# A change to a kernel

A Trainium2 kernel in raw Bass. Each change is traced through the code before it is run; then its result is given, and at the end why.

## The inputs

From the reference program:

~~~python
kernel_name = 'mk_macaron_d2_jaxref_r4_62ea2a'
~~~

The reference program's inputs, by name, type and shape:

~~~text
L0_attn_x: float32 [2, 2048, 256]
L0_attn_Wq: float32 [256, 256]
L0_attn_Wk: float32 [256, 256]
L0_attn_Wv: float32 [256, 256]
L0_attn_Wo: float32 [256, 256]
L0_ffn_gate_w: float32 [2, 256]
L0_ffn_w1: float32 [2, 256, 1024]
L0_ffn_b1: float32 [2, 1024]
L0_ffn_w2: float32 [2, 1024, 256]
L0_ffn_b2: float32 [2, 256]
L0_ffn_sw1: float32 [256, 1024]
L0_ffn_sb1: float32 [1024]
L0_ffn_sw2: float32 [1024, 256]
L0_ffn_sb2: float32 [256]
L1_attn_W_qkv: float32 [256, 256]
L1_attn_W_o: float32 [256, 256]
L1_ffn_w_gate: float32 [704, 256]
L1_ffn_w_up: float32 [704, 256]
L1_ffn_w_down: float32 [256, 704]
~~~

## The kernel

This version passes the check below. Parts that the changes do not touch are left out, as marked.

~~~python
from contextlib import ExitStack
import concourse.bass as bass
from concourse import mybir
F32 = mybir.dt.float32
F32R = mybir.dt.float32r
BF16 = mybir.dt.bfloat16
I32 = mybir.dt.int32
ALU = mybir.AluOpType
ACT = mybir.ActivationFunctionType
AX = mybir.AxisListType
P = 128
LN_EPS = 1e-5
CLIP = 1e-6
QB = 16
FP4_MAX = 6.0
SCALE_FLOOR = 1e-12
class Lanes:
    def __init__(self, nc, ctx):
        self.nc = nc
        self.names = ("tensor", "vector", "scalar", "gpsimd", "sync")
        self.sem = {n: ctx.enter_context(nc.semaphore(f"{n}_done")) for n in self.names}
        self.value = {}
        self.met = {n: {} for n in self.names}
        self.queue = {n: [] for n in self.names}
    def bump(self, sem, by):
        key = id(sem)
        self.value[key] = self.value.get(key, 0) + by
        return sem, self.value[key]
# ... lines 29 to 42 left out
    def do(self, lane, make, after=(), signal=True):
        waits = self.waits(lane, after)
        token = self.bump(self.sem[lane], 1) if signal else None
        self.queue[lane].append((waits, make, self.sem[lane] if signal else None, 1))
        return token
    def pe(self, make, after=(), signal=False):
        return self.do("tensor", make, after, signal)
    def dve(self, make, after=()):
        return self.do("vector", make, after)
    def act(self, make, after=()):
        return self.do("scalar", make, after)
    def pool(self, make, after=()):
        return self.do("gpsimd", make, after)
    def dma(self, sem, out, in_, after=(), lane="sync"):
        waits = self.waits(lane, after)
        token = self.bump(sem, 16)
        self.queue[lane].append((waits, lambda e: e.dma_start(out, in_), sem, 16))
        return token
    def run(self):
        queue, self.queue = self.queue, {n: [] for n in self.names}
        def emit(engine, items):
            for waits, make, sem, by in items:
                for s, v in waits:
                    engine.wait_ge(s, v)
                made = make(engine)
                if sem is not None:
                    made.then_inc(sem, by)
        with self.nc.Block() as block:
            for name in self.names:
                if queue[name]:
                    lane = {"tensor": block.tensor, "vector": block.vector, "scalar": block.scalar,
                                    "gpsimd": block.gpsimd, "sync": block.sync}[name]
                    lane(lambda engine, items=queue[name]: emit(engine, items))
class Slots:
    def __init__(self, buffers):
        self.buffers = list(buffers)
        self.readers = [[] for _ in self.buffers]
        self.turn = 0
    def take(self):
        i = self.turn % len(self.buffers)
        self.turn += 1
        free, self.readers[i] = self.readers[i], []
        return self.buffers[i], free, self.readers[i]
def build_program(nc, A):
    x_in = A["L0_attn_x"]
    nb, L, D = x_in.shape
    T = nb * L // P
    TB = L // P
    KD = D // P
    NE = A["L0_ffn_w1"].shape[0] + 1
# ... lines 93 to 97 left out
    NH = 16
    DH = D // NH
    GT = 4
    G = T // GT
    GW = GT * P
    HPP = P // DH
    assert D == KD * P and KD == 2 and DH == 16 and L % GW == 0 and NE == 3
    with ExitStack() as ctx:
        ln = Lanes(nc, ctx)
        def sb(name, shape, dt=F32, scope=ctx):
            return scope.enter_context(nc.sbuf_tensor(name, shape, dt))
        def sem(name):
            return ctx.enter_context(nc.semaphore(name))
        psum = ctx.enter_context(nc.psum_tensor("psum", [P, 8, 512], F32))
# ... lines 112 to 128 left out
        def tile_stats(t, after):
            a = ln.dve(lambda e: e.bn_stats(stats[:, t, :], x[:, t, :]), after)
            stats_ready[t] = ln.dve(lambda e: e.bn_aggr(mv[:, t, :], stats[:, t, :]), [a])
        def inverse_std(t0, n):
            a = ln.act(lambda e: e.activation(std[:, t0:t0 + n], mv[:, t0:t0 + n, 1], ACT.Sqrt, bias=eps[:, 0:1]),
                       [eps_ready] + stats_ready[t0:t0 + n])
            return ln.dve(lambda e: e.reciprocal(rstd[:, t0:t0 + n], std[:, t0:t0 + n]), [a])
        def normalise(t, out, after):
            return ln.dve(lambda e: e.tensor_scalar(out, x[:, t, :], mv[:, t, 0:1], rstd[:, t:t + 1],
                                                    ALU.subtract, ALU.mult), after)
# ... lines 139 to 149 left out
        INV_MAX = 1.0 / FP4_MAX
        BELOW = 1.0 - 2.0 ** -24
        EXPONENT = 0x7F800000
        MAGIC = 1.5 * 2.0 ** 22
        def quantise(*args):
            steps = quantise_steps(*args)
            while True:
                try:
                    next(steps)
                except StopIteration as end:
                    return end.value
# ... lines 161 to 164 left out
            def blocks(ap):
                return ap.rearrange("p (k j) -> p k j", j=QB)
            def spread(ap):
                return ap.unsqueeze(2).to_broadcast([np_, nbk, QB])
# ... lines 169 to 232 left out
            def down_half(o, q):
                for c in range(C1):
                    n = P if c < C1 - 1 else R1
                    ps, free, readers = PS.take()
                    tr = ln.pe(lambda e, n=n, c=c, ps=ps: e.transpose(ps[0:n, 0:P], dnq[:, c * P:c * P + n],
                                                                      ident[:]), [q] + free, signal=True)
                    readers.append(ln.act(lambda e, n=n, c=c, ps=ps: e.activation(
                        wdT[0:n, c, o * P:(o + 1) * P], ps[0:n, 0:P], ACT.Copy), [tr]))
                    yield
                dnq_free[:] = [tr]
# ... lines 243 to 251 left out
        def ffn0(tag):
            with ExitStack() as scope:
# ... lines 254 to 260 left out
                XN = Slots([sb(f"xn{tag}{i}", [P, D], scope=scope) for i in range(2)])
                XT = Slots([[sb(f"xT{p}{tag}{i}", [P, KD, GW], F32R, scope) for p in ("hi", "lo")]
                            for i in range(2)])
                MK = Slots([sb(f"mask{tag}", [P, NE - 1, GW], scope=scope)])
                HB = Slots([sb(f"hid{tag}{i}", [P, GW], scope=scope) for i in range(2)])
                HS = Slots([[sb(f"hid{p}{tag}{i}", [P, GW], F32R, scope) for p in ("hi", "lo")] for i in range(3)])
                RAW = Slots([sb(f"raw{tag}{i}", [P, GW], scope=scope) for i in range(2)])
                HP = Slots([psum[:, i, :] for i in range(3)])
                TP = Slots([psum[:, 3, :]])
                OP = Slots([psum[:, 4:6, :], psum[:, 6:8, :]])
                s_raw = [sem(f"w_raw{tag}{i}") for i in range(2)]
                def staged(rows, n, src):
                    raw, free, readers = RAW.take()
                    i = (RAW.turn - 1) % 2
                    return raw, ln.dma(s_raw[i], raw[0:rows, 0:n], src, free), readers
# ... lines 276 to 312 left out
                def split_weights(ex):
                    a1 = (A["L0_ffn_sw1"] if ex == 0 else A["L0_ffn_w1"][ex - 1]).rearrange("(k p) h -> p k h", p=P)
                    a2 = (A["L0_ffn_sw2"] if ex == 0 else A["L0_ffn_w2"][ex - 1]).rearrange("(c p) d -> p c d", p=P)
                    for j in range(H0 // GW):
                        for k in range(KD):
                            yield from one_split(a1[:, k, j * GW:(j + 1) * GW],
                                                 [w[:, ex, k, j * GW:(j + 1) * GW] for w in w1], w1_ready, (ex, j))
                    for c in range(0, C0, 2):
                        yield from one_split(a2[:, c:c + 2, :],
                                             [w[:, ex, c:c + 2, :].rearrange("p c d -> p (c d)") for w in w2],
                                             w2_ready, (ex, c // 2))
                def one_split(src, dst, ready, key):
                    raw, free, readers = RAW.take()
                    i = (RAW.turn - 1) % 2
                    out = raw[:] if len(src.shape) == 2 else raw[:].rearrange("p (c d) -> p c d", d=D)
                    got = ln.dma(s_raw[i], out, src, free)
                    hi, lo = dst
                    a = ln.pool(lambda e: e.tensor_copy(hi, raw[:]), [got])
                    ready[key] = ln.pool(lambda e: e.tensor_tensor(lo, raw[:], hi.bitcast(F32), ALU.subtract), [a])
                    readers.append(ready[key])
                    yield
# ... lines 334 to 369 left out
                def gate(g):
                    s = state[g]
                    ps, pfree, preaders = HP.take()
                    product(ps, [(tuple(w[:, k, :] for w in gate_w), tuple(xt[:, k, :] for xt in s["xt"]))
                                 for k in range(KD)], [s["ready"], gate_ready] + pfree)
                    mk, mfree, s["mask_readers"] = MK.take()
                    a = ln.dve(lambda e: e.tensor_scalar(mk[:, 0, :], ps, 0.0, None, ALU.is_le), [last[0]] + mfree)
                    b = ln.dve(lambda e: e.tensor_scalar(mk[:, 1, :], ps, 0.0, None, ALU.is_gt))
                    preaders.append(b)
                    s["mask"], s["mask_ready"] = mk, b
                last = [None]
                def product(ps, pairs, after):
                    n = len(pairs)
                    for k, ((ahi, alo), (bhi, blo)) in enumerate(pairs):
                        for j, (a, b) in enumerate(((ahi, bhi), (ahi, blo), (alo, bhi))):
                            last[0] = ln.pe(lambda e, a=a, b=b, k=k, j=j: e.matmul(
                                ps, a, b, start=(k == j == 0), stop=(k == n - 1 and j == 2)), after,
                                signal=(k == n - 1 and j == 2))
                def finish(g, ps, done, preaders):
                    for j in range(GT // 2):
                        t = g * GT + 2 * j
                        pair = x[:, t:t + 2, :].rearrange("p t d -> p (t d)")
                        u = ln.dve(lambda e, j=j, pair=pair: e.scalar_tensor_tensor(
                            out=pair, in0=ps[:, j, :], scalar=0.5, in1=pair, op0=ALU.mult, op1=ALU.add),
                            [done, state[g]["bias"]])
                        for i in range(2):
                            x_ready[t + i] = u
                            tile_stats(t + i, [u])
                    preaders.append(u)
# ... lines 399 to 404 left out
                    def make_low(at):
                        ex, c, hs, low_part, readers = pending[at]
                        pending[at] = (ex, c, hs, low_part(), readers)
# ... lines 408 to 441 left out
                        def low_part():
                            b = ln.dve(lambda e: e.tensor_tensor(lo[:], hid[:], hi[:].bitcast(F32), ALU.subtract),
                                       [a])
                            hreaders.append(b)
                            return b
# ... lines 447 to 481 left out
        def attn0():
            with ExitStack() as scope:
# ... lines 484 to 496 left out
                def ring(name, shape, n):
                    return Slots([sb(f"{name}{i}", shape, scope=scope) for i in range(n)])
                XN, XT = ring("axn", [P, D], 2), ring("axT", [P, D], 2)
                MN, QK = ring("amn", [P, 2, 2 * D], 1), ring("aqk", [P, 2 * D], 4)
                VW = 32
                V, QT = ring("av", [P, NH * V1 + VW - V1], 4), ring("aqT", [P, 2 * KD, P], 3)
                QE, AT = ring("aqe", [P, KD, HPP, P], 2), ring("aat", [P, NH, P], 2)
                ST, DN = ring("ast", [P, KD, HPP, VW], 2), ring("adn", [P, 2, NH], 2)
                OS = ring("aos", [P, 4 * P], 2)
                AO, AOT = ring("aao", [P, D], 2), ring("aaoT", [P, D], 2)
                WRAW = ring("awraw", [P, KD, D], 2)
# ... lines 508 to 513 left out
                MISC = Slots([psum[:, 0, :]])
                PQK = Slots([psum[:, 1, :]])
                PV = Slots([psum[:, 2, :]])
                PQT = Slots([psum[:, 3, :]])
                PAT = Slots([psum[:, 4, :], psum[:, 5, :]])
                PO = Slots([psum[:, 6, :]])
# ... lines 520 to 525 left out
                def later():
                    yield from turn_attention_weights(["L1_attn_W_qkv", "L1_attn_W_o"], [wqkv1T[:], wo1T[:]],
                                                      WRAW, MISC)
                    yield from quantise_swiglu_weights(scope, MISC)
                C = [{} for _ in range(T)]
                kv_state = {"sum": None}
                def s0_normalise(t, f):
                    f["xn"], free, f["xn_r"] = XN.take()
                    f["xn_ok"] = normalise(t, f["xn"][:], [r, x_ready[t]] + free)
                def s1_turn(t, f):
                    ps, pfree, preaders = MISC.take()
                    xn = f["xn"]
                    for k in range(KD):
                        m = ln.pe(lambda e, k=k: e.transpose(ps[:, k * P:(k + 1) * P], xn[:, k * P:(k + 1) * P],
                                                             ident[:]), [f["xn_ok"]] + pfree, signal=(k == KD - 1))
                    f["xn_r"].append(m)
                    xt, tfree, f["xt_r"] = XT.take()
                    f["xt"] = xt
                    f["xt_ok"] = ln.act(lambda e: e.activation(xt[:], ps[:, 0:D], ACT.Copy), [m] + tfree)
                    preaders.append(f["xt_ok"])
# ... lines 546 to 568 left out
                    def elu():
                        f["qk_ok"] = c = ln.dve(lambda e: e.scalar_tensor_tensor(
                            out=qk[:], in0=pa, scalar=0.0, in1=mn[:, 1, :], op0=ALU.max, op1=ALU.add), [b] + qfree)
                        areaders.append(c)
                        mreaders.append(c)
# ... lines 574 to 611 left out
                def s5_before(t, f):
                    st, sfree, f["st_r"] = ST.take()
                    f["st"] = st
                    if t % TB == 0:
                        f["st_ok"] = ln.dve(lambda e: e.memset(st[:], 0.0), sfree + [szero])
                    else:
                        f["st_ok"] = ln.dve(lambda e: e.tensor_tensor(
                            st[:, :, :, 0:V1],
                            kv.rearrange("p k (h e) -> p k h e", h=HPP),
                            hmask[:, :, 0:V1].unsqueeze(1).to_broadcast([P, KD, HPP, V1]), ALU.mult),
                            [kv_state["sum"], hz, szero] + sfree)
                def s5_running_sum(t, f):
                    qk, v = f["qk"], f["v"]
                    for k in range(KD):
                        m = ln.pe(lambda e, k=k: e.matmul(
                            kv[:, k, :], qk[:, D + k * P:D + (k + 1) * P],
                            v[:, k * HPP * V1:(k + 1) * HPP * V1],
                            start=(t % TB == 0 and k == 0), stop=(t % TB == TB - 1), skip_group_check=True),
                            [f["st_ok"], f["v_ok"]], signal=(k == KD - 1))
                    kv_state["sum"] = m
                    f["qk_r"].append(m)
                def s5_product(t, f):
                    qt, st, at, v = f["qt"], f["st"], f["at"], f["v"]
                    po, pofree, poreaders = PO.take()
                    for q in range(NH // 4):
                        k, h0 = q * 4 // HPP, q * 4 % HPP
                        m = ln.pe(lambda e, q=q, k=k, h0=h0: e.matmul(
                            po[:, q * P:(q + 1) * P], st[:, k, h0:h0 + 4, :].rearrange("p h e -> p (h e)"),
                            qt[:, k, :], start=(q == 0), stop=False, skip_group_check=True),
                            [f["st_ok"]] + pofree, signal=(q == NH // 4 - 1))
                    f["st_r"].append(m)
                    f["qt_r"].append(m)
                    for h in range(NH):
                        r0 = h % 4 * VW
                        m = ln.pe(lambda e, h=h, r0=r0: e.matmul(
                            po[r0:r0 + VW, h // 4 * P:(h // 4 + 1) * P], v[:, h * V1:h * V1 + VW], at[:, h, :],
                            start=False, stop=(h // 4 == NH // 4 - 1), skip_group_check=True,
                            tile_position=(0, r0)), [f["at_ok"], vzero], signal=(h == NH - 1))
                    f["at_r"].append(m)
                    f["v_r"].append(m)
# ... lines 652 to 655 left out
                def s6_divide(t, f):
                    os = f["os"]
                    pt, ptfree, ptreaders = PQT.take()
                    for q in range(NH // 4):
                        m = ln.pe(lambda e, q=q: e.transpose(pt[:, q * P:(q + 1) * P], os[:, q * P:(q + 1) * P],
                                                             ident[:]), [f["os_ok"]] + ptfree,
                                  signal=(q == NH // 4 - 1))
                    f["os_r"].append(m)
                    def divide():
                        dn, dfree, dreaders = DN.take()
                        pov = pt.rearrange("p (h e) -> p h e", h=NH)
                        b = ln.dve(lambda e: e.tensor_scalar(dn[:, 0, :], pov[:, :, DH], CLIP, None, ALU.max),
                                   [m] + dfree)
                        b = ln.dve(lambda e: e.reciprocal(dn[:, 1, :], dn[:, 0, :]), [b])
                        ao, aofree, f["ao_r"] = AO.take()
                        b = ln.dve(lambda e: e.tensor_tensor(
                            ao[:].rearrange("p (h e) -> p h e", h=NH), pov[:, :, 0:DH],
                            dn[:, 1, :].unsqueeze(2).to_broadcast([P, NH, DH]), ALU.mult), [b] + aofree)
                        ptreaders.append(b)
                        dreaders.append(b)
                        f["ao"], f["ao_ok"] = ao, b
                    return divide
                def s7_turn(t, f):
                    ao = f["ao"]
                    ps, pfree, preaders = MISC.take()
                    for k in range(KD):
                        m = ln.pe(lambda e, k=k: e.transpose(ps[:, k * P:(k + 1) * P], ao[:, k * P:(k + 1) * P],
                                                             ident[:]), [f["ao_ok"]] + pfree, signal=(k == KD - 1))
                    f["ao_r"].append(m)
                    aot, tfree, f["aot_r"] = AOT.take()
                    f["aot"] = aot
                    f["aot_ok"] = ln.act(lambda e: e.activation(aot[:], ps[:, 0:D], ACT.Copy), [m] + tfree)
                    preaders.append(f["aot_ok"])
# ... lines 689 to 696 left out
                    def residual():
                        u = ln.dve(lambda e: e.tensor_tensor(x[:, t, :], pv[:, 0:D], x[:, t, :], ALU.add), [m])
                        vreaders.append(u)
                        x_ready[t] = u
                        tile_stats(t, [u])
                    return residual
                def at(n, stage):
                    return stage(n, C[n]) if 0 <= n < T else None
                weights = later()
                at(0, s5_before)
                for n in range(T + 8):
# ... lines 708 to 714 left out
                    at(n - 7, s7_turn)
                    scores = at(n - 4, s4_scores) or iter(())
                    next(scores, None)
                    next(scores, None)
                    at(n - 1, s1_turn)
                    divide = at(n - 6, s6_divide)
                    if n > 8:
                        next(weights, None)
                    elu = at(n - 2, s2_project)
                    if divide:
# ... lines 725 to 727 left out
                    if n > 7:
                        next(weights, None)
                    for _ in scores:
                        pass
# ... lines 732 to 736 left out
        def ffn1(tag, store):
            with ExitStack() as scope:
                XN = Slots([sb(f"fxn{tag}{i}", [P, D], scope=scope) for i in range(2)])
                XQ = Slots([sb(f"fxq{tag}{i}", [P, D], scope=scope) for i in range(4)])
                XT = Slots([sb(f"fxT{tag}{i}", [P, D], scope=scope) for i in range(2)])
                SG = Slots([sb(f"fsg{tag}{i}", [P, H1], scope=scope) for i in range(2)])
                HB = Slots([sb(f"fh{tag}{i}", [P, H1], scope=scope) for i in range(2)])
                HQ = Slots([sb(f"fhq{tag}{i}", [P, H1], scope=scope) for i in range(3)])
                HT = Slots([sb(f"fhT{tag}{i}", [P, C1, P], scope=scope) for i in range(2)])
                TMP = Slots([{"b": sb(f"fqb{tag}{i}", [P, 3, H1 // QB], scope=scope),
                              "y": sb(f"fqy{tag}{i}", [P, 3, H1], scope=scope)} for i in range(2)])
                TMX = Slots([{"b": sb(f"fxb{tag}{i}", [P, 3, D // QB], scope=scope),
                              "y": sb(f"fxy{tag}{i}", [P, 3, D], scope=scope)} for i in range(2)])
                PG = Slots([psum[:, 0:2, :]])
                PU = Slots([psum[:, 2:4, :]])
                PX = Slots([psum[:, 4, :]])
                PH = Slots([psum[:, 5:7, :]])
                PO = Slots([psum[:, 7, :]])
                HW = H1 // 2
                r = inverse_std(0, T)
                xq_of, xt_of, gate_of, h_of, hq_of, ht_of = ({} for _ in range(6))
                def halves(ap):
                    return ap.rearrange("p (j n) -> p j n", j=2)
                def quantise_x(t):
                    xn, xfree, xreaders = XN.take()
                    n = normalise(t, xn[:], [r, x_ready[t]] + xfree)
                    yield
                    tmp, tmfree, tmreaders = TMX.take()
                    xq, qfree, qreaders = XQ.take()
                    q = yield from quantise_steps(xn[:], D, P, tmp, xq[:], [n] + qfree, tmfree)
                    xreaders.append(q)
                    tmreaders.append(q)
                    xq_of[t] = (xq, q, qreaders)
                def turn_x(t):
                    xq, q, qreaders = xq_of.pop(t)
                    ps, pfree, preaders = PX.take()
                    for k in range(KD):
                        m = ln.pe(lambda e, k=k: e.transpose(ps[:, k * P:(k + 1) * P], xq[:, k * P:(k + 1) * P],
                                                             ident[:]), [q] + pfree, signal=(k == KD - 1))
                    qreaders.append(m)
                    xt, tfree, treaders = XT.take()
                    c = ln.act(lambda e: e.activation(xt[:], ps[:, 0:D], ACT.Copy), [m] + tfree)
                    preaders.append(c)
                    xt_of[t] = (xt, c, treaders)
                def product(t, ring, w):
                    xt, c, treaders = xt_of[t]
                    pg, gfree, greaders = ring.take()
                    for j in range(2):
                        for k in range(KD):
                            m = ln.pe(lambda e, j=j, k=k: e.matmul(
                                pg[:, j, 0:HW], xt[:, k * P:(k + 1) * P], w[:, k, j * HW:(j + 1) * HW],
                                start=(k == 0), stop=(k == KD - 1)), [c] + gfree,
                                signal=(j == 1 and k == KD - 1))
                    treaders.append(m)
                    return pg, m, greaders
                def silu(t, pg, m, greaders):
                    sg, sfree, sreaders = SG.take()
                    a = ln.act(lambda e: e.activation(halves(sg[:]), pg[:, :, 0:HW], ACT.Silu), [m] + sfree)
                    greaders.append(a)
                    gate_of[t] = (sg, a, sreaders)
                def hidden(t, pu, m, ureaders):
                    sg, a, sreaders = gate_of.pop(t)
                    h, hfree, hreaders = HB.take()
                    b = ln.dve(lambda e: e.tensor_tensor(halves(h[:]), pu[:, :, 0:HW], halves(sg[:]), ALU.mult),
                               [a, m] + hfree)
                    ureaders.append(b)
                    sreaders.append(b)
                    h_of[t] = (h, b, hreaders)
                def quantise_h(t):
                    h, b, hreaders = h_of.pop(t)
                    tmp, tmfree, tmreaders = TMP.take()
                    hq, hqfree, hqreaders = HQ.take()
                    q = yield from quantise_steps(h[:], H1, P, tmp, hq[:], [b] + hqfree, tmfree)
                    hreaders.append(q)
                    tmreaders.append(q)
                    hq_of[t] = (hq, q, hqreaders)
                def turn_h(t):
# ... lines 814 to 816 left out
                    for c in range(C1):
                        n = P if c < C1 - 1 else R1
                        m = ln.pe(lambda e, c=c, n=n: e.transpose(phf[0:n, c * P:(c + 1) * P],
                                                                  hq[:, c * P:c * P + n], ident[:]),
# ... lines 821 to 829 left out
                def down(t):
                    ht, a, treaders = ht_of.pop(t)
                    po, ofree, oreaders = PO.take()
                    for c in range(C1):
                        n = P if c < C1 - 1 else R1
                        m = ln.pe(lambda e, c=c, n=n: e.matmul(po[:, 0:D], ht[0:n, c, :], wdT[0:n, c, :],
                                                               start=(c == 0), stop=(c == C1 - 1)), [a] + ofree,
                                  signal=(c == C1 - 1))
                    treaders.append(m)
                    return po, m, oreaders
                def residual(t, po, m, oreaders):
                    u = ln.dve(lambda e: e.scalar_tensor_tensor(out=x[:, t, :], in0=po[:, 0:D], scalar=0.5,
                                                                in1=x[:, t, :], op0=ALU.mult, op1=ALU.add), [m])
                    oreaders.append(u)
                    x_ready[t] = u
                    if store:
                        store(t, u)
                    else:
                        tile_stats(t, [u])
                def alternate(*streams):
                    streams = list(streams)
                    while streams:
                        for steps in tuple(streams):
                            if next(steps, streams) is streams:
                                streams.remove(steps)
                            else:
                                yield
                AHEAD = 3
                LAG = 3
                STEPS_BEFORE_HIDDEN = 11
# ... lines 860 to 864 left out
                for t in range(T + LAG):
# ... lines 866 to 879 left out
                    for _ in range(STEPS_BEFORE_HIDDEN):
                        next(steps, None)
                    if t < T:
                        up = product(t, PU, wuT)
# ... lines 884 to 895 left out
        def attn1():
            with ExitStack() as scope:
                NP = 6
                KR = NP * DH
                KM = KR + 3
                HG = 4
                NG = NH // HG
                IC = L // GW
                VW = 32
                KEY = [0, 0, 1, 0, 1, 2]
                QRY = [0, 1, 0, 2, 1, 0]
                XN = Slots([sb(f"sxn{i}", [P, D], scope=scope) for i in range(2)])
                XT = Slots([sb("sxT", [P, KD, GW], scope=scope)])
                PART = Slots([sb(f"spart{i}", [P, 3, GW], BF16, scope=scope) for i in range(2)])
                REST = Slots([sb(f"srest{i}", [P, GW], scope=scope) for i in range(2)])
                V1 = DH + 1
                VB = Slots([sb(f"sv{i}", [P, TB, NH * V1 + VW - V1], scope=scope) for i in range(2)])
                KS = Slots([sb(f"sks{i}", [P, HG, L], BF16, scope=scope) for i in range(2)])
                QS = Slots([sb(f"sqs{i}", [P, HG, L], BF16, scope=scope) for i in range(2)])
                PR = Slots([sb(f"spr{i}", [P, 2, GW], scope=scope) for i in range(3)])
                OT = Slots([sb("sot", [P, GW], scope=scope)])
                NR = HG * GT
                MX = Slots([sb(f"smx{i}", [P, NR], scope=scope) for i in range(2)])
                MXP = Slots([sb(f"smxp{i}", [P, NR, IC], scope=scope) for i in range(2)])
                MR = Slots([sb(f"smr{i}", [NR, P], scope=scope) for i in range(2)])
                MB = Slots([sb(f"smb{i}", [NR, 3, P], BF16, scope=scope) for i in range(2)])
                RD = Slots([sb(f"srd{i}", [P, GT, HG], scope=scope) for i in range(2)])
                AO = sb("sao", [P, TB, D], scope=scope)
                AOT = Slots([sb(f"saoT{i}", [P, D], scope=scope) for i in range(2)])
                parts = nc.dram_tensor("q_parts", [3, D, L * nb], BF16).ap()
                maxima = nc.dram_tensor("row_maxima", [nb * NG * IC, 3, NR, P], BF16).ap()
                s_part = [sem(f"q_parts_out{i}") for i in range(2)]
                s_stack = [sem(f"stack_in{i}") for i in range(2)]
                s_max = [sem(f"max_in{i}") for i in range(2)]
                ST = Slots([psum[:, 0:2, :], psum[:, 2:4, :]])
                PM = Slots([psum[:, 4, :], psum[:, 5, :],psum[:, 7, :]])
                PO = Slots([psum[:, 6, :]])
                MISC = PM
                r = inverse_std(0, T)
                for v in VB.buffers:
                    vz = ln.dve(lambda e, v=v: e.memset(v[:], 0.0))
                    vset = ln.dve(lambda e, v=v: e.memset(
                        v[:, :, 0:NH * V1].rearrange("p t (h e) -> p t h e", e=V1)[:, :, :, DH:V1], 1.0), [vz])
                for b in KS.buffers:
                    kone = ln.dve(lambda e, b=b: e.memset(b[KR:KM], 1.0))
                assert KR % 32 == 0
                ao_readers = []
                def project(b, B):
                    v, vfree, B["v_readers"] = VB.take()
                    B["v"] = v
                    vh = v[:, :, 0:NH * V1].rearrange("p t (h e) -> p t h e", e=V1)
                    B["sent"] = []
                    def turned(g, i, xt, tfree):
                        t = b * TB + g * GT + i
                        xn, xfree, xreaders = XN.take()
                        n = normalise(t, xn[:], [r, x_ready[t]] + xfree)
                        yield
# ... lines 953 to 961 left out
                        return c
                    def query_parts(g, o, xt, c):
                        ps, pfree, preaders = MISC.take()
                        for k in range(KD):
                            m = ln.pe(lambda e, k=k: e.matmul(ps, wqkv1T[:, k, o * P:(o + 1) * P], xt[:, k, :],
                                                              start=(k == 0), stop=(k == KD - 1)),
                                      [c] + pfree, signal=(k == KD - 1))
                        part, ptfree, ptreaders = PART.take()
                        rest, rfree, rreaders = REST.take()
                        a = ln.act(lambda e: e.activation(part[:, 0, :], ps, ACT.Copy), [m] + ptfree)
                        a = ln.dve(lambda e: e.tensor_tensor(rest[:], ps, part[:, 0, :], ALU.subtract), [a] + rfree)
                        preaders.append(a)
                        a = ln.pool(lambda e: e.tensor_copy(part[:, 1, :], rest[:]), [a])
                        a = ln.pool(lambda e: e.tensor_tensor(part[:, 2, :], rest[:], part[:, 1, :], ALU.subtract),
                                    [a])
                        rreaders.append(a)
                        col = b * L + g * GW
                        d = ln.dma(s_part[o], parts[:, o * P:(o + 1) * P, col:col + GW].rearrange("s p n -> p s n"),
                                   part[:], [a])
                        ptreaders.append(d)
                        B["sent"].append(d)
                    def values_of(g, i, xt):
                        ps, pfree, preaders = MISC.take()
                        for k in range(KD):
                            m = ln.pe(lambda e, k=k: e.matmul(ps[:, 0:D], xt[:, k, i * P:(i + 1) * P],
                                                              wqkv1T[:, k, :], start=(k == 0), stop=(k == KD - 1)),
                                      pfree, signal=(k == KD - 1))
                        B["v_ready"] = ln.act(lambda e: e.activation(
                            vh[:, g * GT + i, :, 0:DH], ps[:, 0:D].rearrange("p (h e) -> p h e", h=NH), ACT.Copy),
                            [m, vset] + vfree)
                        preaders.append(B["v_ready"])
                        return m
                    for g in range(IC):
                        xt, tfree, treaders = XT.take()
                        for i in range(GT):
                            c = yield from turned(g, i, xt, tfree)
                            yield
                        for o in range(KD):
# ... lines 1000 to 1005 left out
                def stack(B, g):
                    b = B["b"]
                    ks, kfree, kreaders = KS.take()
                    qs, qfree, qreaders = QS.take()
                    s = s_stack[g % 2]
                    for dst, which, free in ((ks, KEY, kfree), (qs, QRY, qfree)):
                        for j, part in enumerate(which):
                            src = parts[part, g * HG * DH:(g + 1) * HG * DH, b * L:(b + 1) * L]
                            tok = ln.dma(s, dst[j * DH:(j + 1) * DH], src.rearrange("(h f) n -> f h n", f=DH),
                                         B["sent"][-KD:] + free)
                    return dict(ks=ks, qs=qs, ready=tok, readers=(kreaders, qreaders), g=g, B=B)
                def max_steps(S, ic, U):
                    ks, qs = S["ks"], S["qs"]
                    mxp, free, pr = MXP.take()
                    for h in range(HG):
                        for i in range(GT):
                            for jc in range(IC):
                                ps, pfree, preaders = PM.take()
                                q0 = (ic * GT + i) * P
                                m = ln.pe(lambda e, h=h, q0=q0, jc=jc, ps=ps: e.matmul(
                                    ps, qs[0:KR, h, q0:q0 + P], ks[0:KR, h, jc * GW:(jc + 1) * GW],
                                    start=True, stop=True), [S["ready"]] + pfree, signal=True)
                                a = ln.dve(lambda e, h=h, i=i, jc=jc, ps=ps: e.tensor_reduce(
# ... lines 1029 to 1043 left out
                    preaders.append(a)
                    a = ln.pool(lambda e: e.tensor_copy(mb[:, 1, :], mr[:]), [a])
                    a = ln.pool(lambda e: e.tensor_tensor(mb[:, 2, :], mr[:], mb[:, 1, :], ALU.subtract), [a])
                    rreaders.append(a)
                    there = ln.dma(s_max[U["n"] % 2], maxima[U["n"]].rearrange("j r n -> r j n"), mb[:], [a])
                    tok = ln.dma(s_max[U["n"] % 2], qs[KR:KM, :, ic * GW:(ic + 1) * GW],
                                 maxima[U["n"]].rearrange("j (h i) n -> j h (i n)", h=HG), [there])
                    breaders.append(tok)
                    U["max_ready"] = tok
                def attend(U, tail, fill):
                    S, ic = U["S"], U["ic"]
                    ks, qs, g, B = S["ks"], S["qs"], S["g"], S["B"]
                    v = B["v"]
                    po, ofree, oreaders = PO.take()
                    lagged = []
                    def scores(jt, hp):
                        st, sfree, sreaders = ST.take()
                        for i in range(2):
                            hq = 2 * hp + i
                            m = ln.pe(lambda e, i=i, hq=hq: e.matmul(
                                st[:, i, :], ks[0:KM, hq, jt * P:(jt + 1) * P],
                                qs[0:KM, hq, ic * GW:(ic + 1) * GW], start=True, stop=True),
                                [U["max_ready"], kone] + sfree, signal=(i == 1))
                        pr, pfree, prreaders = PR.take()
                        a = ln.act(lambda e: e.activation(pr[:], st, ACT.Exp, scale=float(DH) ** -0.5),
                                   [m] + pfree)
                        sreaders.append(a)
                        lagged.append((jt, hp, pr, a, prreaders))
                    def values(jt, hp, pr, ready, prreaders):
                        for i in range(2):
                            hq = 2 * hp + i
                            c0 = (g * HG + hq) * V1
                            m = ln.pe(lambda e, i=i, hq=hq, c0=c0: e.matmul(
                                po[32 * hq:32 * hq + VW, :], v[:, jt, c0:c0 + VW], pr[:, i, :],
                                start=(jt == 0), stop=(jt == TB - 1), tile_position=(0, 32 * hq)),
                                [ready, B["v_ready"]] + (ofree if jt == 0 else []), signal=(i == 1))
                        prreaders.append(m)
                        return m
                    for jt in range(TB):
                        for hp in range(HG // 2):
                            fill()
                            if len(lagged) > 2:
                                values(*lagged.pop(0))
                            fill()
                            scores(jt, hp)
                            if jt == 1 and hp == 0:
                                tail()
                    while lagged:
                        m = values(*lagged.pop(0))
# ... lines 1093 to 1095 left out
                    for readers in (*S["readers"], B["v_readers"]):
                        readers.append(m)
                    def tail():
                        ps, pfree, preaders = MISC.take()
                        for i in range(GT):
                            m = ln.pe(lambda e, i=i: e.transpose(ps[:, i * P:(i + 1) * P], ot[:, i * P:(i + 1) * P],
                                                                 ident[:]), [c] + pfree, signal=(i == GT - 1))
                        otreaders.append(m)
                        rd, rfree, rreaders = RD.take()
                        w = ps.rearrange("p (t h e) -> p t h e", t=GT, h=HG)
                        a = ln.dve(lambda e: e.reciprocal(rd[:], w[:, :, :, DH]), [m] + rfree)
                        a = ln.dve(lambda e: e.tensor_tensor(
                            AO[:, ic * GT:(ic + 1) * GT, g * HG * DH:(g + 1) * HG * DH].rearrange(
                                "p t (h e) -> p t h e", h=HG), w[:, :, :, 0:DH],
                            rd[:].unsqueeze(3).to_broadcast([P, GT, HG, DH]), ALU.mult), [a] + ao_readers)
                        preaders.append(a)
                        rreaders.append(a)
                        B["out"] = a
                    return tail
                def output(b, B):
                    ao_readers.clear()
                    def tile_out(i, t):
                        ps, pfree, preaders = MISC.take()
                        for k in range(KD):
                            m = ln.pe(lambda e, k=k: e.transpose(ps[:, k * P:(k + 1) * P],
                                                                 AO[:, i, k * P:(k + 1) * P], ident[:]),
                                      [B["out"]] + pfree, signal=(k == KD - 1))
                        ao_readers.append(m)
                        aot, tfree, treaders = AOT.take()
                        c = ln.act(lambda e: e.activation(aot[:], ps[:, 0:D], ACT.Copy), [m] + tfree)
                        preaders.append(c)
                        yield
                        ps2, pfree, preaders = MISC.take()
                        for k in range(KD):
                            m = ln.pe(lambda e, k=k: e.matmul(ps2[:, 0:D], aot[:, k * P:(k + 1) * P], wo1T[:, k, :],
                                                              start=(k == 0), stop=(k == KD - 1)), [c] + pfree,
                                      signal=(k == KD - 1))
                        treaders.append(m)
                        u = ln.dve(lambda e: e.tensor_tensor(x[:, t, :], ps2[:, 0:D], x[:, t, :], ALU.add), [m])
                        preaders.append(u)
                        x_ready[t] = u
                        tile_stats(t, [u])
                        yield
                    for i in range(TB):
                        yield from tile_out(i, b * TB + i)
                batches = [dict(b=b) for b in range(nb)]
                units = [dict(b=b, g=g, ic=ic, n=(b * NG + g) * IC + ic)
                         for b in range(nb) for g in range(NG) for ic in range(IC)]
                def drain(steps):
                    for _ in steps:
                        pass
                aside = iter(())
                def all_maxima():
                    for U in units:
                        U["S"] = stacks[U["b"], U["g"]]
                        yield from max_steps(U["S"], U["ic"], U)
                STEPS = HG * GT * IC + 1
                LEAD = STEPS // 4
                FILLS = TB * HG
                drain(project(0, batches[0]))
                stacks = {(0, 0): stack(batches[0], 0)}
                ahead = all_maxima()
                for _ in range(STEPS + LEAD):
                    next(ahead)
                tail = lambda: None
                for n, U in enumerate(units):
                    if U["ic"] == 0:
                        nxt = (U["b"], U["g"] + 1) if U["g"] + 1 < NG else (U["b"] + 1, 0)
                        if nxt[1] == 0:
                            drain(aside)
                        if nxt[0] < nb:
                            stacks[nxt] = stack(batches[nxt[0]], nxt[1])
                    if (U["g"], U["ic"]) == (0, 1) and U["b"] + 1 < nb:
                        aside = project(U["b"] + 1, batches[U["b"] + 1])
                    turn = [0]
                    taken = [0]
                    def fill(turn=turn, taken=taken):
                        turn[0] += 1
                        while taken[0] * FILLS < turn[0] * STEPS:
                            taken[0] += 1
                            next(ahead, None)
                        if turn[0] > 6 and turn[0] % 4 == 0:
                            next(aside, None)
                    first_of_batch = U["g"] == 0 and U["ic"] == 0 and U["b"] > 0
                    if first_of_batch:
                        old = tail
                        def tail(old=old, U=U):
                            old()
                            U["put"] = output(U["b"] - 1, batches[U["b"] - 1])
                        def fill(fill0=fill, U=U, turn=turn):
                            fill0()
                            if "put" in U and turn[0] % 2:
                                next(U["put"], None)
                    tail = attend(U, tail, fill)
                    if first_of_batch:
                        drain(U["put"])
                tail()
                drain(output(nb - 1, batches[nb - 1]))
                ln.run()
        out_dram = A["out"].rearrange("b (t p) d -> p (b t) d", p=P)
        s_out = sem("x_out")
        ready = {}
        def store(t, u):
            if t is None:
                last = (s_out, ln.value[id(s_out)])
                ln.queue["sync"].append((ln.waits("sync", [last]), lambda e: e.nop(), None, 0))
                return
            ready[t] = u
            if t % GT == GT - 1:
                g = t // GT
                ln.dma(s_out, out_dram[:, g * GT:(g + 1) * GT, :], x[:, g * GT:(g + 1) * GT, :], [u])
# ... lines 1207 to 1213 left out
_INS = ['L0_attn_x', 'L0_attn_Wq', 'L0_attn_Wk', 'L0_attn_Wv', 'L0_attn_Wo', 'L0_ffn_gate_w', 'L0_ffn_w1',
        'L0_ffn_b1', 'L0_ffn_w2', 'L0_ffn_b2', 'L0_ffn_sw1', 'L0_ffn_sb1', 'L0_ffn_sw2', 'L0_ffn_sb2',
        'L1_attn_W_qkv', 'L1_attn_W_o', 'L1_ffn_w_gate', 'L1_ffn_w_up', 'L1_ffn_w_down']
def kernel(**inputs):
    import numpy as _np
    import concourse.bacc as _bacc
    from concourse import mybir as _mybir
    from concourse.bass_utils import run_bass_kernel_spmd as _run
    nc = _bacc.Bacc("TRN2", target_bir_lowering=False, num_devices=1)
    arrays, args = {}, {}
    for name in _INS:
        a = _np.ascontiguousarray(inputs[name])
        arrays[f"in_{name}_dram"] = a
        args[name] = nc.dram_tensor(f"in_{name}_dram", a.shape, _mybir.dt.from_np(a.dtype), kind="ExternalInput").ap()
    shape = inputs["L0_attn_x"].shape
    args["out"] = nc.dram_tensor("out_0_dram", shape, _mybir.dt.float32, kind="ExternalOutput").ap()
# ... lines 1230 to 1233 left out
~~~

## The check

Each version is built for the chip and then run in the instruction-level simulator with its race detector on. The run must end, and the outputs must be finite and agree with the reference within bounds. A version can fail by a data race, a semaphore race, a deadlock, NaN or inf, wrong values, a read of memory that it has not written, or a refusal by the build. The simulator fills memory that was never written with NaN and refuses most reads of bytes that still belong to an earlier tile.

## Change 1, to the kernel above

~~~diff
--- before.py
+++ after.py
@@ -933,11 +933,12 @@
                 MISC = PM
                 r = inverse_std(0, T)
                 for v in VB.buffers:
-                    vz = ln.dve(lambda e, v=v: e.memset(v[:], 0.0))
-                    vset = ln.dve(lambda e, v=v: e.memset(
-                        v[:, :, 0:NH * V1].rearrange("p t (h e) -> p t h e", e=V1)[:, :, :, DH:V1], 1.0), [vz])
+                    ln.pool(lambda e, v=v: e.memset(v[:, :, NH * V1:], 0.0))
+                    vset = ln.pool(lambda e, v=v: e.memset(
+                        v[:, :, 0:NH * V1].rearrange("p t (h e) -> p t h e", e=V1)[:, :, :, DH:V1], 1.0))
+                kone = vset
                 for b in KS.buffers:
-                    kone = ln.dve(lambda e, b=b: e.memset(b[KR:KM], 1.0))
+                    kone = ln.pool(lambda e, b=b: e.memset(b[KR:KM], 1.0), [kone])
                 assert KR % 32 == 0
                 ao_readers = []
                 def project(b, B):
@@ -971,7 +972,7 @@
                         a = ln.act(lambda e: e.activation(part[:, 0, :], ps, ACT.Copy), [m] + ptfree)
                         a = ln.dve(lambda e: e.tensor_tensor(rest[:], ps, part[:, 0, :], ALU.subtract), [a] + rfree)
                         preaders.append(a)
-                        a = ln.pool(lambda e: e.tensor_copy(part[:, 1, :], rest[:]), [a])
+                        a = ln.pool(lambda e: e.tensor_copy(part[:, 1, :], rest[:]), [a, kone])
                         a = ln.pool(lambda e: e.tensor_tensor(part[:, 2, :], rest[:], part[:, 1, :], ALU.subtract),
                                     [a])
                         rreaders.append(a)
@@ -1112,14 +1113,13 @@
                         rreaders.append(a)
                         B["out"] = a
                     return tail
-                def output(b, B):
-                    ao_readers.clear()
+                def output(U):
                     def tile_out(i, t):
                         ps, pfree, preaders = MISC.take()
                         for k in range(KD):
                             m = ln.pe(lambda e, k=k: e.transpose(ps[:, k * P:(k + 1) * P],
                                                                  AO[:, i, k * P:(k + 1) * P], ident[:]),
-                                      [B["out"]] + pfree, signal=(k == KD - 1))
+                                      [U["B"]["out"]] + pfree, signal=(k == KD - 1))
                         ao_readers.append(m)
                         aot, tfree, treaders = AOT.take()
                         c = ln.act(lambda e: e.activation(aot[:], ps[:, 0:D], ACT.Copy), [m] + tfree)
@@ -1136,8 +1136,8 @@
                         x_ready[t] = u
                         tile_stats(t, [u])
                         yield
-                    for i in range(TB):
-                        yield from tile_out(i, b * TB + i)
+                    for i in range(U["ic"] * GT, (U["ic"] + 1) * GT):
+                        yield from tile_out(i, U["b"] * TB + i)
                 batches = [dict(b=b) for b in range(nb)]
                 units = [dict(b=b, g=g, ic=ic, n=(b * NG + g) * IC + ic)
                          for b in range(nb) for g in range(NG) for ic in range(IC)]
@@ -1176,21 +1176,21 @@
                             next(ahead, None)
                         if turn[0] > 6 and turn[0] % 4 == 0:
                             next(aside, None)
-                    first_of_batch = U["g"] == 0 and U["ic"] == 0 and U["b"] > 0
-                    if first_of_batch:
-                        old = tail
-                        def tail(old=old, U=U):
-                            old()
-                            U["put"] = output(U["b"] - 1, batches[U["b"] - 1])
-                        def fill(fill0=fill, U=U, turn=turn):
-                            fill0()
-                            if "put" in U and turn[0] % 2:
-                                next(U["put"], None)
+                    before = units[n - 1] if n else None
+                    put = [iter(())]
+                    if before and before["g"] == NG - 1:
+                        def tail(turned_over=tail, before=before, put=put):
+                            turned_over()
+                            put[0] = output(before)
+                        def fill(fill_maxima=fill, put=put, turn=turn):
+                            fill_maxima()
+                            if turn[0] % 4 == 1:
+                                next(put[0], None)
+                    U["B"] = batches[U["b"]]
                     tail = attend(U, tail, fill)
-                    if first_of_batch:
-                        drain(U["put"])
+                    drain(put[0])
                 tail()
-                drain(output(nb - 1, batches[nb - 1]))
+                drain(output(units[-1]))
                 ln.run()
         out_dram = A["out"].rearrange("b (t p) d -> p (b t) d", p=P)
         s_out = sem("x_out")
~~~

### Trace

1. Hunks in order.
 - V setup: DVE's full zero of each `VB` buffer becomes a GpSimd memset of the tail columns plus a GpSimd memset of the ones columns. The `KS` ones on partitions KR:KM move to GpSimd and are chained through `kone`.
 - `query_parts`: the GpSimd copy into `part[:, 1, :]` also waits `kone`.
 - `output(U)`: takes a unit, reads `U["B"]["out"]`, covers GT tiles of `U["ic"]`, and no longer clears `ao_readers`. It touches AO, AOT, the MISC banks (4, 5, 7), `wo1T`, `ident`, x, `stats` and mv.
 - Main loop: a `put` holder, a new `tail` wrapper whenever the previous unit has g == NG-1, a new `fill`, `U["B"]`, and a final `output(units[-1])`.

2. Who writes the V bytes now? V1 = 17, VW = 32, so NH * V1 = 272 and the row is 272 + 15 = 287 columns. The tail memset writes 272:287 for every tile. The ones memset writes column 16 of each of the 16 groups. The remaining columns 0:16 of each group are written by `values_of` into `vh[:, g * GT + i, :, 0:DH]`. The last head reads c0 = 15 * 17 = 255 up to 287, exactly the row's end. Head 0 reads 0:32, which is its own group and 15 columns of the next. No column lacks a writer, provided every tile is projected before `values`.

3. Is every tile projected first? Batch 0 has `drain(project(0, batches[0]))`. A later batch is drained by `drain(aside)` when nxt[1] == 0, at (b, 3, 0), before its stack. The loop that calls `values_of` is partly left out but untouched. `values` waits `B["v_ready"]`, the newest `values_of` token after that drain, and ACT completes in FIFO order. All the bytes from step 2 exist when PE reads.

4. The tail memset's token is discarded. Can a reader overtake it? `do` signals by default, so each GpSimd memset adds 1. If the count was n, buffer 0 takes n+1 and n+2, and buffer 1 takes n+3 and n+4. `vset` is n+4, and that count needs all four completions, whatever the Q7 cores do relative to each other. The Trainium skill (GPSIMD Engine Reference) warns that consecutive Pool instructions are not a barrier between cores, but that completion gates whoever waits on the semaphore. The two memsets write disjoint columns and neither reads, so no wait is needed between them. `values_of` waits `[m, vset] + vfree`, and PE reaches both memsets through ACT's token.

5. `KS` ones: partitions 96:99 of a bf16 SBUF buffer; no PSUM is involved. Buffer 0's memset waits `vset` (n+4) and becomes n+5. Buffer 1's waits n+5 and becomes n+6. `scores` waits `kone` = n+6 before reading `ks[0:KM]`. The stack DMAs write `dst[j * DH:(j + 1) * DH]`, rows 0:96, disjoint from 96:99. The maximum matmuls read only 0:KR. Closed by `[U["max_ready"], kone]`.

6. The added `[a, kone]`: `kone` is assigned in attn1 before `project` first runs, and its memsets sit earlier on the same GpSimd queue. They depend on nothing from DVE or PE, so no cycle forms. The wait merely orders later increments behind n+6. The body of `waits` is left out, but this token has the same form as every other.

7. The new memsets start without waits on memory of an earlier scope. Could GpSimd run ahead of that scope's readers, where DVE would not have? The separation rests on `ln.run()` closing a `nc.Block()` per phase. The passing `ffn0` issues its RAW DMA with only `free`, initially empty, into scoped buffers on the sync lane. That shows the design relying on separation between phases for lanes other than DVE. Where the earlier phases call `run` is left out, so a small residue remains and no printed line shows a race.

8. Loop by hand, taking IC = 2 as an example (TB = 8, units n = 0..7 per batch).
 - n = 0: `before` is None, `put[0]` is empty, `U["B"]` is set.
 - n = 1 to 6: the previous g is 0, 0, 1, 1, 2, 2, so there is no wrapper.
 - n = 7, unit (3,1): before = (3,0). `def tail(turned_over=tail, ...)` evaluates its default before rebinding, so the old tail is held and there is no recursion.
 - n = 8, unit (b+1,0,0): before = (3,1), so the second half is put out.
 - The final unit's own half comes from `tail()` and `output(units[-1])`.
 Each of the tiles 0..3 and 4..7 is updated once per batch.

9. Is AO complete when `output((3,0))` reads it? At n = 7 the attend call reaches jt = 1, hp = 0 and calls the wrapper. The old tail writes AO tiles 0:4, head columns 192:256, and sets `B["out"]`. Only then does `put[0] = output(before)` exist. The transposes look up `U["B"]["out"]` when generated. Here `before["B"]` was set one trip earlier and is the same dict as `S["B"]`. That DVE token follows the tails of (0,0), (1,0) and (2,0) in the strict FIFO, so all 256 columns are covered.

10. Can a later tail overwrite AO before PE has read it? At n = 8 the old tail (b,3,1) writes tiles 4:8 while output(3,0) read 0:4, and that output was drained at the end of n = 7 anyway. At n = 9 the tail of (b+1,0,0) writes tiles 0:4 with `[a] + ao_readers`, which now contains the four reads of output(3,0). At n = 10 tiles 4:8 are written after output(3,1) was drained in n = 8, its tokens also in the list. Without `clear()` the list only gains older, lower PE counts. They are already met and can block nothing.

11. Can `drain(put[0])` take the stale empty iterator? The list is read after `attend` returns, and jt == 1 always occurs with TB ≥ 4. In `fill`, turn 1 and 5 step the empty iterator. In the example, with FILLS = 32, turns 9, 13, 17, 21, 25 and 29 make six of the eight steps, and the drain does the rest. No two outputs are open together.

12. PSUM interleaving with `max_steps`: `tile_out` takes a bank, appends `preaders.append(c)` before its yield, then takes `ps2` and appends `u` before the next yield. No bank is left across a yield without its reader. For AOT, `treaders.append(m)` precedes the next tile's take. Part of `max_steps` is left out but unchanged.

13. Output of batch b now starts while b is still attended at (3,1). Does anyone still need x or mv of those tiles? `normalise` for batch b ran in `project`, fully emitted earlier on DVE, and the PE transposes that waited for it come before the `m` that the residual add waits for. The ACT read of mv in `inverse_std` is behind `r`, which the normalises waited on. Attention itself uses v, ks and qs, not x.

14. No fault stands. The riskiest new access is the next batch's tail writing AO over tiles that output read, closed by `[a] + ao_readers`. Behind it comes the unzeroed V, closed by the column count and `[m, vset] + vfree`. The residue is the phase boundary in step 7. The forecast is that the version passes.

Verdict before the run: it passes the check (chance of passing: 90 in 100).

### Result

The version passed the check.

## Why change 1 passed

A near version failed with a data race:

~~~text
RaceCondition: Serialization hazard (Pool instruction with Q7 core 6 writing SBUF partitions 96-111 then Pool instruction with Q7 core 0 writing SBUF partitions 96-111): the earlier instruction is Pool instruction #347 and engine Pool is only synchronized with Pool instructions through #343 when the current instruction issues; two Q7 cores both reading, or both writing, the same 16 SBUF partitions at the same time can corrupt data and hang the Pool engine (seen on trn2 hardware). Make the Pool engine wait for the earlier instruction's completion before it issues the current one.
Earlier instruction:
[cut]
~~~

From that version to this one (the hunks that bear on the fault; 4 others are left out):

~~~diff
--- before.py
+++ after.py
@@ -937,6 +937,7 @@
                     vset = ln.pool(lambda e, v=v: e.memset(
                         v[:, :, 0:NH * V1].rearrange("p t (h e) -> p t h e", e=V1)[:, :, :, DH:V1], 1.0))
+                kone = vset
                 for b in KS.buffers:
-                    kone = ln.pool(lambda e, b=b: e.memset(b[KR:KM], 1.0))
+                    kone = ln.pool(lambda e, b=b: e.memset(b[KR:KM], 1.0), [kone])
                 assert KR % 32 == 0
                 ao_readers = []
@@ -972,5 +973,5 @@
                         a = ln.dve(lambda e: e.tensor_tensor(rest[:], ps, part[:, 0, :], ALU.subtract), [a] + rfree)
                         preaders.append(a)
-                        a = ln.pool(lambda e: e.tensor_copy(part[:, 1, :], rest[:]), [a])
+                        a = ln.pool(lambda e: e.tensor_copy(part[:, 1, :], rest[:]), [a, kone])
                         a = ln.pool(lambda e: e.tensor_tensor(part[:, 2, :], rest[:], part[:, 1, :], ALU.subtract),
                                     [a])
~~~

The sensitive place is the `KS` memset. `b[KR:KM]` starts at partition KR = 6 * 16 = 96. Pool cores are counted from the operand's start partition, so its core 0 writes partitions 96-98. The `VB` memsets start at partition 0, and their core 6 writes 96-111. The buffers are disjoint, but two cores still write the same 16-partition group.

`kone = vset` with `[kone]` makes Pool wait for the last `VB` memset before issuing the first `KS` memset. The near version had no wait there. Its message, core 6 then core 0 on 96-111, synchronized only through #343, fits that pair. Instruction #347 is likely the second buffer's ones memset, the last of four.

The reverse overlap is `part[:, 1, :]`, a start-0 copy whose core 6 writes 96-111 after core 0 of a `KS` memset. `[a, kone]` orders it; a failure without that wait is not run.

The deciding rule comes from the message: two Q7 cores must not both read or both write one 16-partition group at once, whatever the bytes. The Trainium skill's GPSIMD page supports the premise that consecutive Pool instructions do not synchronize the cores. In the starting kernel these memsets ran on DVE, with no Q7 core involved.

On a chip. No chip run of this version is shown, and a pass in the simulator leaves that open.

The trace in hindsight. Right outcome, but the main Pool risk was never asked about. Step 5 recorded the protecting waits (`vset` before the first `KS` memset) yet closed only on disjoint rows and PE's wait.

Step 4 gives a reason that does not hold: "The two memsets write disjoint columns and neither reads, so no wait is needed between them". Disjoint bytes do not clear this hazard. That pair needs no wait because, besides writing disjoint columns, both memsets start at partition 0, so each 16-partition group keeps the same core.

Step 6 is false: "The wait merely orders later increments behind n+6". It keeps core 6 of the copy off partitions 96-111 while core 0 of a `KS` memset writes there.

Step 14 is false in "The riskiest new access is the next batch's tail writing AO". The near run failed at the start-96 memset after start-0 memsets.

The counts hold on recount: 287 columns, n+4 to n+6, and, for the IC = 2 example, units 7 and 8 and six of eight output steps. Step 7 rested partly on left-out `run` calls; the simulator pass settles that doubt for the checker only.

To carry over. When memsets or copies move to GpSimd, number the Q7 cores from each operand's start partition. Where consecutive Pool instructions start at different partitions, check for a completion wait if different cores write one 16-partition group, even in separate buffers.
